# A change to a kernel

A Trainium2 kernel in raw Bass. Each change is traced through the code before it is run; then its result is given, and at the end why.

## The inputs

From the reference program:

~~~python
kernel_name = 'mk_recurrent_d1_jaxref_r4_c4e8fe'
_drawn_inputs = setup_inputs
def setup_inputs(seed: int=0):
    np.random.seed(seed)
    _w = jnp.asarray
    def _L0_attn_setup():
        import jax, jax.numpy as jnp
        import numpy as np
        B, N, E = (4, 1024, 512)
        H_DIM = 512
        HEADS = 16
        DH = H_DIM // HEADS
        LN_EPS = 1e-05
        def _heads(t):
            b, n, _ = t.shape
            return t.reshape(b, n, HEADS, DH).transpose(0, 2, 1, 3)
        def _layernorm(x, g, b):
            mu = jnp.mean(x, axis=-1, keepdims=True)
            var = jnp.mean(jnp.square(x - mu), axis=-1, keepdims=True)
            return (x - mu) * jax.lax.rsqrt(var + LN_EPS) * g + b
        key = jax.random.key(seed)
        ks = jax.random.split(key, 10)
        s = 1.0 / np.sqrt(E)
        so = 1.0 / np.sqrt(H_DIM)
        return {'x': jax.random.normal(ks[0], (B, N, E), jnp.float32), 'Wqk': jax.random.normal(ks[1], (E, H_DIM), jnp.float32) * s, 'bqk': jnp.zeros((H_DIM,), jnp.float32), 'Wv': jax.random.normal(ks[2], (E, H_DIM), jnp.float32) * s, 'bv': jnp.zeros((H_DIM,), jnp.float32), 'Wu': jax.random.normal(ks[3], (E, H_DIM), jnp.float32) * s, 'bu': jnp.zeros((H_DIM,), jnp.float32), 'Wo': jax.random.normal(ks[4], (H_DIM, E), jnp.float32) * so, 'bo': jnp.zeros((E,), jnp.float32), 'ln_g': jnp.ones((H_DIM,), jnp.float32), 'ln_b': jnp.zeros((H_DIM,), jnp.float32)}
    _L0_attn_in = _L0_attn_setup()
    def _L0_ffn_setup():
        import jax, jax.numpy as jnp
        import numpy as np
        DIM_IN = 512
        DIM_HIDDEN = 2048
        key = jax.random.key(seed)
        k_x, k_g, k_u, k_d = jax.random.split(key, 4)
        s_in = 1.0 / np.sqrt(DIM_IN)
        s_hid = 1.0 / np.sqrt(DIM_HIDDEN)
        x = jax.random.normal(k_x, (4, 512, DIM_IN), dtype=jnp.float32)
        w_gate = jax.random.uniform(k_g, (DIM_HIDDEN, DIM_IN), jnp.float32, -s_in, s_in)
        w_up = jax.random.uniform(k_u, (DIM_HIDDEN, DIM_IN), jnp.float32, -s_in, s_in)
        w_down = jax.random.uniform(k_d, (DIM_IN, DIM_HIDDEN), jnp.float32, -s_hid, s_hid)
        return {'x': x, 'w_gate': w_gate, 'w_up': w_up, 'w_down': w_down}
    _L0_ffn_in = _L0_ffn_setup()
    _d = {'L0_attn_x': _L0_attn_in['x'], 'L0_attn_Wqk': _L0_attn_in['Wqk'], 'L0_attn_bqk': _L0_attn_in['bqk'], 'L0_attn_Wv': _L0_attn_in['Wv'], 'L0_attn_bv': _L0_attn_in['bv'], 'L0_attn_Wu': _L0_attn_in['Wu'], 'L0_attn_bu': _L0_attn_in['bu'], 'L0_attn_Wo': _L0_attn_in['Wo'], 'L0_attn_bo': _L0_attn_in['bo'], 'L0_attn_ln_g': _L0_attn_in['ln_g'], 'L0_attn_ln_b': _L0_attn_in['ln_b'], 'L0_ffn_w_gate': _L0_ffn_in['w_gate'], 'L0_ffn_w_up': _L0_ffn_in['w_up'], 'L0_ffn_w_down': _L0_ffn_in['w_down']}
    _x0 = _d['L0_attn_x']
    _d['L0_attn_x'] = jax.random.normal(jax.random.fold_in(jax.random.key(seed), 1), (1, 2048, 512), dtype=_x0.dtype)
    del _x0
    return _d
def setup_inputs(seed=0):
    import zlib
    import numpy as np
    out = dict(_drawn_inputs(seed))
    spreads = {'L0_attn_bqk': (0.0, 0.458),
     'L0_attn_bv': (0.0, 0.569),
     'L0_attn_bu': (0.0, 0.8),
     'L0_attn_bo': (0.0, 0.8),
     'L0_attn_ln_g': (1.0, 0.6),
     'L0_attn_ln_b': (0.0, 0.8)}
    factors = {}
    for name, (base, spread) in spreads.items():
        noise = np.random.default_rng([zlib.crc32(name.encode()), seed]).standard_normal(out[name].shape)
        drawn = base * np.exp(spread * noise) if base else spread * noise
        out[name] = jnp.asarray(drawn.astype(out[name].dtype))
    for name, factor in factors.items():
        out[name] = (out[name] * factor).astype(out[name].dtype)
    return out
~~~

## The kernel

This version passes the check below. Parts that the changes do not touch are left out, as marked.

~~~python
from contextlib import ExitStack
import numpy as np
import concourse.bass as bass
from concourse import mybir
from concourse.alu_op_type import AluOpType as ALU
ACT = mybir.ActivationFunctionType
F32 = mybir.dt.float32
F32R = mybir.dt.float32r
P = 128
TILE = 512
EPS = 1e-5
WARM_UP, WARM_UP_X = 20, 9
# ... lines 13 to 17 left out
def build(nc, x, xT, w_in, w_down, w_v, w_o, bqk, bu, bo, ln_g, ln_b, bv, outT):
    N, D = x.shape
    NT = N // TILE
    NB = TILE // P
    NK = D // P
    NCP = w_down.shape[0]
    NG = w_in.shape[0]
    OP = 2 * P
    SLOT = N_PROD * OP
    assert D == TILE and NT == 4 and NB == 4 and NK == 4 and NG == 2 * NCP + 4
    K0, U0, GATE0 = 0, 2, 4
    LAST = 2 * NG - 1
    ctx = ExitStack()
    with ctx:
        def sb(name, shape, dt=F32):
            return ctx.enter_context(nc.sbuf_tensor(name, shape, dt))
        def sem(name):
            return ctx.enter_context(nc.semaphore(name))
        def scratch(name, shape):
            return nc.dram_tensor(name, shape, F32).ap()
        q_dram = scratch("q_dram", (NT, P, NK, TILE))
        u_dram = scratch("u_dram", (NT, P, NK, TILE))
        y_dram = scratch("y_dram", (NT, P, NK, TILE))
        g_dram = scratch("g_dram", (2, P, NK, TILE))
        xb_hi = [sb(f"xb{j}_hi", [P, NK, TILE], F32R) for j in range(2)]
        xb_lo = [sb(f"xb{j}_lo", [P, NK, TILE], F32R) for j in range(2)]
        xt_hi = sb("xt_hi", [P, 8, TILE], F32R)
        xt_lo = sb("xt_lo", [P, 8, TILE], F32R)
        wop_hi = sb("wop_hi", [P, 2 * SLOT], F32R)
        wop_lo = sb("wop_lo", [P, 2 * SLOT], F32R)
        wd_hi = sb("wd_hi", [P, 2, TILE], F32R)
        wd_lo = sb("wd_lo", [P, 2, TILE], F32R)
        h_hi = sb("h_hi", [P, 4, TILE], F32R)
        h_lo = sb("h_lo", [P, 4, TILE], F32R)
        raw = sb("raw", [P, 4, TILE])
        raw_down = sb("raw_down", [P, 2, TILE])
        wsum = sb("wsum", [P, 4, OP])
        p1 = sb("p1", [P, TILE])
        u2 = sb("u2", [P, TILE])
        u3 = sb("u3", [P, TILE])
        g = sb("g", [P, 4, TILE])
        hb = sb("hb", [P, 4, TILE])
        f = sb("f", [P, 8, TILE])
        ra = sb("ra", [P, 8, TILE])
        rb = sb("rb", [P, 8, TILE])
        kvblk = sb("kvblk", [P, NK, P])
# ... lines 64 to 71 stand in the diff
        half = sb("half", [P, NB])
        bv_all = u3
        BQK, BU, BO, LNG, LNB = range(5)
        bank = [ctx.enter_context(nc.psum_tensor(f"bank{b}", [P, TILE], F32)) for b in range(8)]
        BA, BB, BC, BD = range(4)
        consts_loaded = sem("consts_loaded")
        bv_loaded = sem("bv_loaded")
        x_loaded = [[sem(f"x{j}_loaded{b}") for b in range(NB)] for j in range(2)]
        w_loaded = [sem(f"w_loaded{j}") for j in range(2)]
# ... lines 81 to 85 left out
        xt_loaded = [sem(f"xt_loaded{t}") for t in range(NT)]
# ... lines 87 to 89 left out
        g_stored = sem("g_stored")
        y_stored = sem("y_stored")
# ... lines 92 to 102 stand in the diff
        z_normal = sem("z_normal")
        tr_ready = sem("tr_ready")
# ... lines 105 to 116 left out
        w_split = sem("w_split")
# ... lines 118 to 121 left out
        u2_done = sem("u2_done")
        u3_done = sem("u3_done")
        c11_done = sem("c11_done")
        c22_done = sem("c22_done")
        c21_done = sem("c21_done")
        c12_done = sem("c12_done")
# ... lines 128 to 142 left out
        o_ready = sem("o_ready")
# ... lines 144 to 157 left out
        def nat(i):
            return half_of(f if i < 2 else rb, i % 2)
# ... lines 160 to 169 left out
        def v_ring(p):
            return (NG + 1) * p
        def parts(r, n):
            return 4 * r + n + (r > 0) + (r > NG + 1)
# ... lines 174 to 179 left out
        def wv_of(tensor, p, k, columns=slice(0, TILE)):
            at = k * TILE if p == 0 else 2 * SLOT - (k + 1) * TILE
            return tensor[:, at + columns.start:at + columns.stop]
        V_PIECES = [[(0, slice(0, TILE)), (1, slice(0, TILE)), (2, slice(0, TILE)), (3, own), (3, spill)]
                    for own, spill in ((slice(0, OP), slice(OP, TILE)), (slice(OP, TILE), slice(0, OP)))]
        def raw_slot(r):
            return raw[:, 2 * (r % 2):2 * (r % 2) + 2, :]
        def raw_of(gamma):
            return raw_slot(ring(gamma))
        def raw_v(p, k):
            return raw_slot(v_ring(p) + k // 2)[:, k % 2, :]
# ... lines 191 to 205 left out
        def gate(p, c):
            return NG * p + GATE0 + 2 * c
        def up(p, c):
            return gate(p, c) + 1
# ... lines 210 to 214 left out
            return (4 if t == 2 else 0) + m
        def prods(gamma, n=N_PROD):
# ... lines 217 to 232 stand in the diff
                r = ring(gamma)
                sp.wait_ge(w_split, parts(r, 0) if gamma % NG == 0 else parts(r - 2, 4))
                sp.dma_start(raw_of(gamma), w_in[gamma % NG]).then_inc(w_loaded[r % 2], 16)
# ... lines 236 to 244 left out
            def store_u(p, g_):
                sp.wait_ge(u_done, 6 * p + 3 * (g_ + 1))
                sp.wait_ge(c11_done, group(p, U0 + g_) + 1)
                for j in range(2):
                    sp.dma_start(u_dram[2 * p + j][:, 2 * g_:2 * g_ + 2, :], (hb, g)[g_][:, j::2, :])\
# ... lines 250 to 257 stand in the diff
                             (cols[:, BO, :], bo), (cols[:, LNG, :], ln_g), (cols[:, LNB, :], ln_b)):
                sp.dma_start(dst, src).then_inc(consts_loaded, 16)
# ... lines 260 to 262 left out
            for p in range(2):
# ... lines 264 to 269 left out
                load_raw(gate(p, 0))
# ... lines 271 to 274 left out
                for c in range(NCP):
                    if c < NCP - 1:
# ... lines 277 to 283 stand in the diff
                        load_raw(group(1, K0 + 1))
                    load_down(NCP * p + c + 1)
                    if p == 0 and c == 1:
# ... lines 287 to 289 left out
                        load_x(2)
                        load_x(3)
                    if p == 1 and c == 0:
                        sp.wait_ge(kv_added, 1 + NT)
# ... lines 294 to 298 left out
                    if p == 1 and c % 2 == 0 and 2 <= c <= 6:
                        s = c // 2
                        sp.wait_ge(o_ready, NB * s)
# ... lines 302 to 306 left out
            sp.wait_ge(w_split, parts(ring(LAST), 4))
            sp.dma_start(raw[:, :, :], w_o).then_inc(wo_loaded, 16)
            sp.wait_ge(o_ready, NB * NT)
            sp.dma_start(y_fp32(0), y_dram[0]).then_inc(y_loaded[0], 16)
            sp.wait_ge(h_done, 3 * 2 * NCP)
            sp.wait_ge(c11_done, LAST + 1)
# ... lines 313 to 320 left out
            def store_out(t, m, done, n):
                sp.wait_ge(done, n)
# ... lines 323 to 325 left out
            sp.wait_ge(zt_ready, NK * NT)
            sp.dma_start(gate_of(1), g_dram[1]).then_inc(g_loaded[1], 16)
            sp.wait_ge(y_done, NK * NT)
# ... lines 329 to 333 left out
            for t in range(1, NT - 1):
                for m in range(NK):
                    store_out(t, m, out_done_pool, NK * t + m + 1)
            for m in range(NK):
                store_out(NT - 1, m, out_done_dve, m + 1)
# ... lines 339 to 347 stand in the diff
                if gamma >= 1:
                    pool.wait_ge(w_split, parts(ring(gamma - 1), 4))
                pool.tensor_tensor(wsum[:, 0, :], c1[:, 0:OP], c1[:, OP:2 * OP], ALU.add).then_inc(s_sum, 1)
                pool.tensor_tensor(wsum[:, 2, :], c0[:, 0:OP], c1[:, 0:OP], ALU.subtract).then_inc(s_sum, 1)
                pool.wait_ge(s_sum, 4 * gamma + 1)
                pool.tensor_tensor(wsum[:, 1, :], wsum[:, 0, :], c0[:, 0:OP], ALU.subtract).then_inc(s_sum, 1)
                pool.wait_ge(s_sum, 4 * gamma + 3)
                pool.tensor_tensor(wsum[:, 3, :], c0[:, OP:2 * OP], wsum[:, 1, :], ALU.subtract).then_inc(s_sum, 1)
            def weight_los(gamma, which=range(4)):
# ... lines 357 to 359 left out
                for n in which:
                    src, op, ops = operands[n]
                    pool.wait_ge(w_hi, parts(ring(gamma), n + 1))
                    pool.tensor_tensor(wop(wop_lo, gamma, op, ops), src, f32(wop(wop_hi, gamma, op, ops)), ALU.subtract)\
                        .then_inc(w_split, 1)
            def weights(gamma):
# ... lines 366 to 373 stand in the diff
            def down_los(C):
                for u in range(2):
                    pool.wait_ge(d_hi, 2 * C + u + 1)
                    pool.tensor_tensor(wd_lo[:, u, :], raw_down[:, u, :], f32(wd_hi[:, u, :]), ALU.subtract)\
                        .then_inc(d_split, 1)
            def token_sums(p):
                b21, b12, b22 = (two(ra, o) for o in (1, 2, 3))
                pool.wait_ge(x_copied, 2 * NB * (p + 1))
                pool.tensor_tensor(two(rb, T3), b22, b12, ALU.subtract).then_inc(t_sum_pool, 1)
                pool.wait_ge(t_sum_dve, 2 * p + 2)
                pool.tensor_tensor(two(rb, T4), b21, two(rb, T2), ALU.subtract).then_inc(t_sum_pool, 1)
            pool.memset(half[:, :], -0.5).then_inc(half_ready, 1)
            pool.memset(ident[:, :], 0.0).then_inc(ident_zeroed, 1)
            pool.wait_ge(ident_zeroed, 1)
# ... lines 388 to 395 stand in the diff
            for p in range(2):
                if p == 0:
# ... lines 398 to 405 left out
                weights(gate(p, 1))
                for c in range(1, NCP):
                    weights(up(p, c))
                    if c < NCP - 1:
                        weights(gate(p, c + 1))
                    elif p == 0:
                        token_sums(1)
                        wv_los(1)
                    down_los(NCP * p + c)
                    if p == 0 and c in (3, 5):
                        power(2 + c // 4)
                    if p == 1 and c % 2 == 1:
                        power(NT + c // 2)
            for k in range(NK):
                pool.wait_ge(wo_hi, k + 1)
                pool.tensor_tensor(wo_of(wop_lo, k), raw[:, k, :], f32(wo_of(wop_hi, k)), ALU.subtract)\
                    .then_inc(wo_split, 1)
            for t in range(NT - 1):
                pool.wait_ge(xt_loaded[t], 16)
                for m in range(NK):
                    pool.wait_ge(s_taken, NK * t + m + 1)
                    pool.tensor_tensor(residual(t)[:, m, :], gate_of(t)[:, m, :], residual(t)[:, m, :], ALU.add)\
                        .then_inc(out_done_pool, 1)
        @block.scalar
        def _(act):
            def weight_his(gamma, which=range(4)):
                if gamma > LAST:
# ... lines 433 to 441 left out
                if 0 in which:
                    act.wait_ge(w_loaded[r % 2], 16 * raw_loads(r))
# ... lines 444 to 449 left out
                if 1 in which:
# ... lines 451 to 453 left out
                if 2 in which:
# ... lines 455 to 459 left out
                if 3 in which:
# ... lines 461 to 463 left out
            def wv_his(p, which=range(5)):
                r = v_ring(p)
                for n in which:
                    k, part = V_PIECES[p][n]
                    if n in (0, 2):
                        act.wait_ge(w_loaded[(r + k // 2) % 2], 16 * (1 if p == 0 else raw_loads(r - 2 + k // 2) + 1))
                    if p == 1 and n == 0:
                        act.wait_ge(prod_done, prods(gate(0, NCP - 1)))
                    if p == 1 and n == len(V_PIECES[p]) - 1:
                        act.wait_ge(prod_done, prods(up(0, NCP - 1), 6))
                    act.activation(wv_of(wop_hi, p, k, part), raw_v(p, k)[:, part], ACT.Copy).then_inc(w_hi, 1)
# ... lines 475 to 480 left out
            def x_normals(i):
                act.wait_ge(ln_shift, i)
                for b in range(NB):
                    act.activation(nat(i)[:, b, :], nat(i)[:, b, :], ACT.Identity, bias=shift[:, b:b + 1],
                                   scale=rstd[:, b:b + 1]).then_inc(x_normal, 1)
            def x_copy(i, b):
                tokens = slice(b * P, (b + 1) * P)
                act.wait_ge(tr_ready, NB * i + b + 1)
# ... lines 489 to 496 stand in the diff
                    act.activation(xb_hi[i][:, :, tokens], half_of(ra, i)[:, :, tokens], ACT.Copy).then_inc(x_hi, 1)
            def x_op_his(which):
                for n in which:
# ... lines 500 to 502 left out
                    else:
                        act.wait_ge(x_copied, NB * NT)
# ... lines 505 to 512 left out
                        act.wait_ge(t_sum_pool, 2 * p + (1 if op == T3 else 2))
                    act.activation(two(xt_hi, op), two(rb, op), ACT.Copy).then_inc(t_hi, 1)
            def v_silus(i, blocks):
# ... lines 516 to 528 stand in the diff
                act.wait_ge(prod_done, prods(gamma, 1))
                if gamma >= 1:
                    act.wait_ge(u2_done, gamma)
                act.activation(p1[:, :], bank[BA][:, :], ACT.Copy).then_inc(p1_done, 1)
            def k_elus(p, j, meanwhile):
# ... lines 534 to 538 left out
                act.activation(kq[0][:, 2 * j, :], bank[BA][:, :], ACT.Identity, bias=cols[:, BQK, 2 * j:2 * j + 1])\
                   .then_inc(c11_done, 1)
# ... lines 541 to 544 left out
                for n, (i, done) in enumerate(((BLOCK_22, c22_done), (BLOCK_11, c11_done), (BLOCK_21, c21_done),
                                               (BLOCK_12, c12_done))):
                    if n == 3:
                        meanwhile()
                    act.wait_ge(done, gamma + 1)
# ... lines 550 to 552 left out
            def u_silus(p, j):
                gamma = group(p, U0 + j)
                home = (hb, g)[j]
                def in_place(i, done):
                    act.wait_ge(done, gamma + 1)
# ... lines 558 to 563 left out
                act.activation(home[:, BLOCK_11, :], bank[BA][:, :], ACT.Silu, bias=cols[:, BU, 2 * j:2 * j + 1])\
                   .then_inc(c11_done, 1)
                in_place(BLOCK_21, c21_done)
                in_place(BLOCK_12, c12_done)
# ... lines 568 to 576 left out
            def gate_silus(gamma):
                def in_place(i, done):
                    act.wait_ge(done, gamma + 1)
# ... lines 580 to 584 left out
                act.activation(g[:, BLOCK_11, :], bank[BA][:, :], ACT.Silu).then_inc(c11_done, 1)
                in_place(BLOCK_21, c21_done)
                in_place(BLOCK_12, c12_done)
            def h_his(C, gamma):
                if C >= 1:
                    act.wait_ge(f_ready, 8 * C)
                def rounded(i, done, n):
                    act.wait_ge(done, n)
# ... lines 593 to 608 left out
            def wo_his(ks):
                act.wait_ge(wo_loaded, 16)
                for k in ks:
                    act.wait_ge(prod_done, prods(gate(1, NCP - 1)) if k < NK - 1 else prods(LAST, 6))
                    act.activation(wo_of(wop_hi, k), raw[:, k, :], ACT.Copy).then_inc(wo_hi, 1)
            def y_his(t):
                if t < NT - 1:
                    act.wait_ge(y_loaded[t], 16)
                else:
                    act.wait_ge(y_done, NK * NT)
                act.wait_ge(prod_done, prods(LAST, (3, 5, 7, 6)[t]))
                for m in range(NK):
                    act.activation(y_part(xb_hi, xt_hi, t)[:, m, :], y_fp32(t)[:, m, :], ACT.Copy).then_inc(y_hi, 1)
            for p in range(2):
                if p == 1:
                    t_his(1)
                    for b in range(NB):
                        v_silus(2, range(b, b + 1))
                    v_silus(3, range(0, NB))
# ... lines 628 to 630 left out
                    snapshot(group(1, K0))
                else:
                    weight_his(group(0, K0), range(3, 4))
                    snapshot(group(0, K0))
                    v_silus(1, range(3, NB))
                    weight_his(group(0, K0 + 1))
                k_elus(p, 0, lambda: snapshot(group(p, K0 + 1)))
                weight_his(group(p, U0))
                k_elus(p, 1, lambda: snapshot(group(p, U0)))
# ... lines 640 to 642 left out
                snapshot(group(p, U0 + 1))
                weight_his(gate(p, 0))
                u_silus(p, 1)
                k_nats(2 * p + 1)
                snapshot(gate(p, 0))
                weight_his(up(p, 0))
                down_his(NCP * p)
                gate_silus(gate(p, 0))
                weight_his(gate(p, 1))
                snapshot(up(p, 0))
# ... lines 653 to 661 stand in the diff
                        wo_his(range(0, NK - 1))
                    else:
# ... lines 664 to 670 left out
                    snapshot(up(p, c))
# ... lines 672 to 674 left out
                    if p == 0 and c == NCP - 1:
                        x_op_his(range(1, 2))
                        wv_his(1, range(0, 4))
                        x_op_his(range(2, 3))
# ... lines 679 to 686 stand in the diff
            y_his(2)
# ... lines 688 to 722 stand in the diff
                    tokens = slice(b * P, (b + 1) * P)
                    dve.tensor_tensor(xb_lo[i][:, :, tokens], half_of(ra, i)[:, :, tokens], f32(xb_hi[i][:, :, tokens]),
                                      ALU.subtract).then_inc(x_split, 1)
            def x_op_los(n):
                j, o = ((1, 0), (0, 0), (0, 1), (1, 1))[n]
                dve.wait_ge(x_hi, 2 * NB + n + 1)
                dve.tensor_tensor(xb_lo[j][:, 2 * o:2 * o + 2, :], two(ra, 2 * j + o), f32(xb_hi[j][:, 2 * o:2 * o + 2, :]),
                                  ALU.subtract).then_inc(x_split, 1)
            def token_sums(p):
                b11, b12, b22 = (two(ra, o) for o in (0, 2, 3))
                dve.wait_ge(x_copied, 2 * NB * (p + 1))
                dve.tensor_tensor(two(rb, T1), b12, b11, ALU.subtract).then_inc(t_sum_dve, 1)
                dve.wait_ge(t_sum_dve, 2 * p + 1)
                dve.tensor_tensor(two(rb, T2), b22, two(rb, T1), ALU.subtract).then_inc(t_sum_dve, 1)
            def t_los(p, which=range(4)):
                for n in which:
                    op = (T2, T3, T1, T4)[n]
                    dve.wait_ge(t_hi, 4 * p + n + 1)
                    dve.tensor_tensor(two(xt_lo, op), two(rb, op), f32(two(xt_hi, op)), ALU.subtract).then_inc(t_split, 1)
            def v_biases(i, blocks):
                for b in blocks:
# ... lines 744 to 760 stand in the diff
            v_biases(0, range(3, NB))
            x_los(1, range(1, NB))
# ... lines 763 to 772 left out
            def u_sums(gamma, meanwhile=None):
                dve.wait_ge(p1_done, gamma + 1)
                if gamma >= 1:
                    dve.wait_ge(c12_done, gamma)
                dve.wait_ge(prod_done, prods(gamma, 2))
                dve.tensor_tensor(u2[:, :], bank[BB][:, :], p1[:, :], ALU.add).then_inc(u2_done, 1)
                if meanwhile:
                    meanwhile()
                dve.wait_ge(u2_done, gamma + 1)
                dve.wait_ge(prod_done, prods(gamma, 3))
                dve.tensor_tensor(u3[:, :], bank[BD][:, :], u2[:, :], ALU.add).then_inc(u3_done, 1)
            def c22(gamma, dst, bias=None):
                dve.wait_ge(u3_done, gamma + 1)
                dve.wait_ge(prod_done, prods(gamma, 4))
                block_sum(dst, BC, u3, bias).then_inc(c22_done, 1)
            def c21(gamma, dst, bias=None):
                dve.wait_ge(prod_done, prods(gamma, 6))
                block_sum(dst, BD, u2, bias).then_inc(c21_done, 1)
            def c12(gamma, dst, bias=None):
                dve.wait_ge(prod_done, prods(gamma, 7))
                block_sum(dst, BC, u2, bias).then_inc(c12_done, 1)
            def block_sum(dst, psum, u, bias):
                if bias is None:
                    return dve.tensor_tensor(dst, bank[psum][:, :], u[:, :], ALU.add)
                return dve.scalar_tensor_tensor(out=dst, in0=bank[psum][:, :], scalar=bias, in1=u[:, :],
                                                op0=ALU.add, op1=ALU.add)
# ... lines 799 to 828 left out
            def kv_add(t):
# ... lines 830 to 832 left out
                for j in range(P // DH):
                    own = slice(j * DH, (j + 1) * DH)
                    add = dve.tensor_tensor(kvblk[own, :, own], kvblk[own, :, own], kv[own, :, own], ALU.add)
                add.then_inc(kv_added, 1)
            def h_product(C, gamma, i):
                if i == BLOCK_11:
                    dve.wait_ge(c11_done, gamma)
                    dve.wait_ge(prod_done, prods(gamma, 5))
                    dve.tensor_tensor(hb[:, i, :], bank[BA][:, :], g[:, i, :], ALU.mult).then_inc(c11_done, 1)
                    return
                n, done = {BLOCK_22: (1, c22_done), BLOCK_21: (2, c21_done), BLOCK_12: (3, c12_done)}[i]
                dve.wait_ge(gate_done, 3 * C + n)
                dve.wait_ge(done, gamma + 1)
                dve.tensor_tensor(hb[:, i, :], hb[:, i, :], g[:, i, :], ALU.mult).then_inc(h_done, 1)
            def h_lo_part(C, n, i):
                dve.wait_ge(h_rounded, 4 * C + n)
                dve.tensor_tensor(h_lo[:, i, :], hb[:, i, :], f32(h_hi[:, i, :]), ALU.subtract).then_inc(h_split, 1)
# ... lines 850 to 891 left out
            def f_add(C, n):
                dve.wait_ge(f_ready, 8 * C + n + 1)
                source = bank[4 + n % NK][:, :]
                if C % NCP == 0:
                    dve.tensor_copy(f[:, n, :], source).then_inc(f_added, 1)
                else:
                    dve.tensor_tensor(f[:, n, :], f[:, n, :], source, ALU.add).then_inc(f_added, 1)
            def o_block(b):
                return bank[4 + b][:, :]
            def y_products(s):
                dve.wait_ge(u_loaded, 16 * (s + 1))
                for m in range(NK):
                    dve.wait_ge(zg_done, NK * s + m + 1)
                    dve.tensor_tensor(half_of(ra, 1)[:, m, :], half_of(ra, 1)[:, m, :], half_of(rb, 1)[:, m, :], ALU.mult)\
                       .then_inc(y_done, 1)
            def y_los(t, which=range(NK)):
                for m in which:
                    dve.wait_ge(y_hi, NK * t + m + 1)
                    dve.tensor_tensor(y_part(xb_lo, xt_lo, t)[:, m, :], y_fp32(t)[:, m, :],
                                      f32(y_part(xb_hi, xt_hi, t)[:, m, :]), ALU.subtract).then_inc(y_split, 1)
            def s_take(t, m):
# ... lines 913 to 917 left out
                dve.scalar_tensor_tensor(out=gate_of(t)[:, m, :], in0=bank[s_bank(t, m)][:, :],
                                         scalar=cols[:, BO, m:m + 1], in1=gate_of(t)[:, m, :],
                                         op0=ALU.add, op1=ALU.mult).then_inc(s_taken, 1)
            for p in range(2):
# ... lines 922 to 939 left out
                u_sums(gate(p, 0))
                gate_blocks(gate(p, 0))
# ... lines 942 to 944 left out
                for c in range(1, NCP):
                    C = NCP * p + c
                    u_sums(gate(p, c))
                    gate_blocks(gate(p, c))
# ... lines 949 to 959 stand in the diff
                    if C == NCP - 1:
                        up_blocks_before_v(C, up(p, c))
                    elif C == 2 * NCP - 1:
                        up_blocks_at_end(C, up(p, c))
# ... lines 964 to 970 stand in the diff
                            dve.wait_ge(zt_ready, NK * s)
                        else:
                            for j in range(2):
                                dve.wait_ge(q_stored[j], 32)
                        z_apply(NT + s, o_block, half_of(rb, 0))
            for n in range(8):
# ... lines 977 to 983 stand in the diff
                s_take(1, m)
            y_los(3)
            for m in range(NK):
                s_take(2, m)
            dve.wait_ge(xt_loaded[NT - 1], 16)
            for m in range(NK):
                s_take(NT - 1, m)
                dve.wait_ge(s_taken, NK * (NT - 1) + m + 1)
                dve.tensor_tensor(residual(NT - 1)[:, m, :], gate_of(NT - 1)[:, m, :], residual(NT - 1)[:, m, :], ALU.add)\
                   .then_inc(out_done_dve, 1)
        @block.tensor
        def _(pe):
            def product(out, w, a, first, last, onto=False):
                pe.matmul(out, w[0], a[0], start=first, stop=False, skip_group_check=onto)
                pe.matmul(out, w[0], a[1], start=False, stop=False, skip_group_check=onto)
                return pe.matmul(out, w[1], a[0], start=False, stop=last, skip_group_check=onto)
# ... lines 1000 to 1007 stand in the diff
                    elif i >= 2:
                        pe.wait_ge(f_added, 8 * (2 * i - 1) + NK + b + 1)
                    pe.wait_ge(x_normal, NB * i + b + 1)
                    for k in range(NK):
                        last = pe.transpose(out[:, k * P:(k + 1) * P], nat(i)[:, b, k * P:(k + 1) * P], ident[:, :])
                    last.then_inc(tr_ready, 1)
            def project_v(i, b):
                p, j = i // 2, i % 2
                if p == 0:
                    pe.wait_ge(x_split, NB * i + b + 1)
                else:
                    pe.wait_ge(x_split, 2 * NB + 3 + j)
                if i % 2 == 1:
                    pe.wait_ge(v_biased, NB * (i - 1) + b + 1)
                elif i == 2:
                    pe.wait_ge(f_added, 8 * (NCP - 2) + NK + b + 1)
                tokens = slice(b * P, (b + 1) * P)
                for k in range(NK):
                    if j == 0 and b == 0:
                        pe.wait_ge(w_split, parts(v_ring(p), k + 1 + k // 3))
                    last = product(bank[4 + b][:, :], (xb_hi[j][:, k, tokens], xb_lo[j][:, k, tokens]),
                                   (wv_of(wop_hi, p, k), wv_of(wop_lo, p, k)), k == 0, k == NK - 1)
# ... lines 1030 to 1037 stand in the diff
            def one_product(gamma, n, psum, op, xo, first):
                pe.wait_ge(w_split, parts(ring(gamma), (1, 2, 3, 2, 1, 4, 3)[n]))
                operand_ready(gamma, n)
                w_his, w_los = wop(wop_hi, gamma, op), wop(wop_lo, gamma, op)
                x_his, x_los = op_of(xb_hi, xt_hi, xo), op_of(xb_lo, xt_lo, xo)
                for k in range(2):
                    block = slice(k * P, (k + 1) * P)
                    done = product(bank[psum][:, :], (w_his[:, block], w_los[:, block]), (x_his[:, k, :], x_los[:, k, :]),
                                   first and k == 0, k == 1, not first)
                done.then_inc(prod_done, 1)
            def run_group(gamma):
                pe.wait_ge(c11_done, gamma)
# ... lines 1050 to 1052 left out
                one_product(gamma, 0, BA, A11, 0, True)
                pe.wait_ge(u2_done, gamma)
                one_product(gamma, 1, BB, S2, 1, True)
                pe.wait_ge(c21_done, gamma)
                one_product(gamma, 2, BD, S3, 2, True)
                pe.wait_ge(c12_done, gamma)
                one_product(gamma, 3, BC, S1, 3, True)
                pe.wait_ge(p1_done, gamma + 1)
                one_product(gamma, 4, BA, A12, 4, False)
                pe.wait_ge(u3_done, gamma + 1)
                one_product(gamma, 5, BD, A22, 5, False)
                pe.wait_ge(c22_done, gamma + 1)
                one_product(gamma, 6, BC, S4, 6, False)
            def transpose_k(t):
# ... lines 1067 to 1069 left out
                elif t == 2:
# ... lines 1071 to 1089 left out
            def project_down(C):
                c = C % NCP
                for n in range(8):
# ... lines 1093 to 1097 left out
                    elif C == NCP - 1 and n < NK:
                        pe.wait_ge(v_biased, NB * (NT - 1) + n + 1)
# ... lines 1100 to 1108 left out
                    for u in range(2):
                        i = 2 * u + t
                        block = slice(m * P, (m + 1) * P)
# ... lines 1112 to 1114 left out
            def attend(s, C):
                pe.wait_ge(kv_added, 1 + NT)
                pe.wait_ge(q_loaded, 16 * (s + 1))
                for b in range(NB):
# ... lines 1119 to 1122 left out
                    last.then_inc(o_ready, 1)
            def transpose_z(s, C):
                pe.wait_ge(z_normal, NB * (s + 1))
                for m in range(NK):
                    pe.wait_ge(f_added, 8 * C + NK + m + 1)
                    for b in range(NB):
                        last = pe.transpose(bank[4 + m][:, b * P:(b + 1) * P], half_of(rb, 0)[:, b, m * P:(m + 1) * P],
# ... lines 1130 to 1141 stand in the diff
                else:
                    pe.wait_ge(s_taken, 2 * NK)
                y = [(y_part(xb_hi, xt_hi, t)[:, k, :], y_part(xb_lo, xt_lo, t)[:, k, :]) for k in range(NK)]
                wo = [[(wo_of(wop_hi, k)[:, m * P:(m + 1) * P], wo_of(wop_lo, k)[:, m * P:(m + 1) * P])
                       for m in range(NK)] for k in range(NK)]
                if t == 0:
# ... lines 1148 to 1154 stand in the diff
                    return
                pe.wait_ge(y_split, NK * (t + 1))
                for m in range(NK):
# ... lines 1158 to 1170 stand in the diff
                run_group(group(p, U0))
                transpose_k(2 * p)
# ... lines 1173 to 1175 left out
                run_group(gate(p, 0))
                accumulate_kv(2 * p + 1)
                run_group(up(p, 0))
                for c in range(1, NCP):
                    C = NCP * p + c
                    run_group(gate(p, c))
# ... lines 1182 to 1191 left out
            transpose_z(NT - 1, 2 * NCP - 1)
            for t in range(1, NT):
# ... lines 1194 to 1231 left out
~~~

## The check

Each version is built for the chip and then run in the instruction-level simulator with its race detector on. The run must end, and the outputs must be finite and agree with the reference within bounds. A version can fail by a data race, a semaphore race, a deadlock, NaN or inf, wrong values, a read of memory that it has not written, or a refusal by the build. The simulator fills memory that was never written with NaN and refuses most reads of bytes that still belong to an earlier tile.

## Change 1, to the kernel above

~~~diff
--- before.py
+++ after.py
@@ -64,12 +64,9 @@
         cols = sb("cols", [P, 5, NK])
         ident = sb("ident", [P, P])
         stats = sb("stats", [P, NB, 6])
-        mean, mean_sum, mean_dif, dev_sum, var_in, var_out = (
-            sb(name, [P, NB]) for name in ("mean", "mean_sum", "mean_dif", "dev_sum", "var_in", "var_out"))
+        moments = sb("moments", [P, NB, 2])
         shift = sb("shift", [P, NB])
-        veps = sb("veps", [P, NB])
         rstd = sb("rstd", [P, NB])
-        half = sb("half", [P, NB])
         bv_all = u3
         BQK, BU, BO, LNG, LNB = range(5)
         bank = [ctx.enter_context(nc.psum_tensor(f"bank{b}", [P, TILE], F32)) for b in range(8)]
@@ -92,11 +89,8 @@
         out_stored = sem("out_stored")
         ident_zeroed = sem("ident_zeroed")
         ident_ready = sem("ident_ready")
-        half_ready = sem("half_ready")
         ln_stats = sem("ln_stats")
-        ln_halves = sem("ln_halves")
-        ln_terms = sem("ln_terms")
-        ln_veps = sem("ln_veps")
+        ln_moments = sem("ln_moments")
         ln_rstd = sem("ln_rstd")
         ln_shift = sem("ln_shift")
         x_normal = sem("x_normal")
@@ -217,16 +211,17 @@
             return N_PROD * gamma + n
         @block.sync
         def _(sp):
-            def load_x(i):
-                for b in range(NB):
+            def load_half_wv(r, n):
+                sp.dma_start(raw_slot(r + n), w_v[:, 2 * n:2 * n + 2, :]).then_inc(w_loaded[(r + n) % 2], 16)
+            def load_x(i, blocks=range(NB)):
+                for b in blocks:
                     sp.dma_start(nat(i)[:, b, :], x[i * TILE + b * P:i * TILE + (b + 1) * P, :])\
                       .then_inc(x_loaded[i % 2][b], 16)
-            def load_wv(p):
-                r = v_ring(p)
+            def load_wv_again():
+                r = v_ring(1)
                 for n in range(2):
-                    if p == 1:
-                        sp.wait_ge(w_split, parts(r - 2 + n, 4))
-                    sp.dma_start(raw_slot(r + n), w_v[:, 2 * n:2 * n + 2, :]).then_inc(w_loaded[(r + n) % 2], 16)
+                    sp.wait_ge(w_split, parts(r - 2 + n, 4))
+                    load_half_wv(r, n)
             def load_raw(gamma):
                 if gamma > LAST:
                     return
@@ -250,8 +245,11 @@
                       .then_inc(u_stored[g_], 16)
             def load_bv():
                 sp.dma_start(bv_all[:, :], bv.partition_broadcast(P)).then_inc(bv_loaded, 16)
-            load_x(0)
-            load_wv(0)
+            load_x(0, range(0, 1))
+            load_half_wv(0, 0)
+            load_x(0, range(1, 2))
+            load_half_wv(0, 1)
+            load_x(0, range(2, NB))
             load_bv()
             load_x(1)
             for dst, src in ((cols[:, BQK, :], bqk), (cols[:, BU, :], bu),
@@ -277,7 +275,7 @@
                         load_raw(gate(p, c + 1))
                         load_raw(up(p, c + 1))
                     elif p == 0:
-                        load_wv(1)
+                        load_wv_again()
                         load_raw(group(1, K0))
                         sp.wait_ge(c22_done, up(0, c) + 1)
                         load_bv()
@@ -339,9 +337,10 @@
             sp.wait_ge(out_stored, 16 * NK * NT)
         @block.gpsimd
         def _(pool):
-            def power(n):
-                pool.wait_ge(ln_veps, n + 1)
-                pool.tensor_tensor(rstd[:, :], veps[:, :], half[:, :], ALU.pow).then_inc(ln_rstd, 1)
+            def power(n, blocks=slice(0, NB)):
+                pool.wait_ge(ln_moments, NB * n + blocks.stop)
+                pool.tensor_scalar(rstd[:, blocks], moments[:, blocks, 1], EPS, -0.5, ALU.add, ALU.pow)\
+                    .then_inc(ln_rstd, blocks.stop - blocks.start)
             def weight_sums(gamma):
                 c0, c1 = raw_of(gamma)[:, 0, :], raw_of(gamma)[:, 1, :]
                 pool.wait_ge(w_loaded[ring(gamma) % 2], 16 * raw_loads(ring(gamma)))
@@ -366,8 +365,9 @@
                 if gamma <= LAST:
                     weight_sums(gamma)
                     weight_los(gamma)
-            def wv_los(p):
-                for n, (k, part) in enumerate(V_PIECES[p]):
+            def wv_los(p, which=range(5)):
+                for n in which:
+                    k, part = V_PIECES[p][n]
                     pool.wait_ge(w_hi, parts(v_ring(p), n + 1))
                     pool.tensor_tensor(wv_of(wop_lo, p, k, part), raw_v(p, k)[:, part], f32(wv_of(wop_hi, p, k, part)),
                                        ALU.subtract).then_inc(w_split, 1)
@@ -382,14 +382,17 @@
                 pool.tensor_tensor(two(rb, T3), b22, b12, ALU.subtract).then_inc(t_sum_pool, 1)
                 pool.wait_ge(t_sum_dve, 2 * p + 2)
                 pool.tensor_tensor(two(rb, T4), b21, two(rb, T2), ALU.subtract).then_inc(t_sum_pool, 1)
-            pool.memset(half[:, :], -0.5).then_inc(half_ready, 1)
             pool.memset(ident[:, :], 0.0).then_inc(ident_zeroed, 1)
             pool.wait_ge(ident_zeroed, 1)
             pool.affine_select(out=ident[:, :], in_=ident[:, :], compare_op=ALU.not_equal, fill=1.0,
                                base=0, pattern=[[-1, P]], channel_multiplier=1).then_inc(ident_ready, 1)
-            pool.wait_ge(half_ready, 1)
-            power(0)
-            wv_los(0)
+            power(0, slice(0, 1))
+            wv_los(0, range(0, 1))
+            power(0, slice(1, 2))
+            wv_los(0, range(1, 3))
+            power(0, slice(2, 3))
+            power(0, slice(3, 4))
+            wv_los(0, range(3, 5))
             power(1)
             weight_sums(group(0, K0))
             weight_los(group(0, K0), range(0, 3))
@@ -489,8 +492,8 @@
                 act.activation(half_of(ra, i % 2)[:, :, tokens],
                                bank[(b if i < 2 else 4 + b)][:, :].rearrange("p (k n) -> p k n", k=NK), ACT.Copy)\
                    .then_inc(x_copied, 1)
-            def x_parts(i):
-                for b in range(NB):
+            def x_parts(i, blocks=range(NB)):
+                for b in blocks:
                     tokens = slice(b * P, (b + 1) * P)
                     x_copy(i, b)
                     act.wait_ge(x_copied, NB * i + b + 1)
@@ -516,13 +519,14 @@
                 for b in blocks:
                     act.wait_ge(v_biased, NB * i + b + 1)
                     act.activation(v_home(i)[:, b, :], v_home(i)[:, b, :], ACT.Silu).then_inc(v_done, 1)
-            wv_his(0)
-            x_parts(0)
+            wv_his(0, range(0, 2))
+            x_parts(0, range(0, 1))
+            wv_his(0, range(2, 5))
+            x_parts(0, range(1, NB))
             x_normals(1)
+            x_parts(1)
             weight_his(group(0, K0), range(0, 3))
-            v_silus(0, range(0, 2))
-            x_parts(1)
-            v_silus(0, range(2, NB))
+            v_silus(0, range(0, NB))
             t_his(0)
             v_silus(1, range(0, 3))
             def snapshot(gamma):
@@ -653,9 +657,11 @@
                 h_his(NCP * p, up(p, 0))
                 for c in range(1, NCP):
                     C = NCP * p + c
+                    snapshot(gate(p, c))
                     weight_his(up(p, c))
-                    snapshot(gate(p, c))
                     gate_silus(gate(p, c))
+                    if p == 0 and c in (4, 6):
+                        x_normals(c // 2)
                     if c < NCP - 1:
                         weight_his(gate(p, c + 1))
                     elif p == 1:
@@ -679,8 +685,6 @@
                         wv_his(1, range(4, 5))
                         x_op_his(range(3, 4))
                     h_his(C, up(p, c))
-                    if p == 0 and c in (3, 5):
-                        x_normals(2 + c // 4)
             y_his(1)
             zgs(NT - 1)
             f_silus(1)
@@ -688,35 +692,40 @@
             y_his(3)
         @block.vector
         def _(dve):
-            def ln_stats_of(n, source, arrived):
+            def ln_block(b, source):
+                dve.bn_stats(stats[:, b, :], source).then_inc(ln_stats, 1)
+            def ln_moments_of(n, b):
+                dve.wait_ge(ln_stats, NB * n + b + 1)
+                dve.bn_aggr(moments[:, b, :], stats[:, b, :]).then_inc(ln_moments, 1)
+            def ln_scale_of(n, source, arrived):
                 for b in range(NB):
                     arrived(b)
-                    dve.bn_stats(stats[:, b, :], source(b)).then_inc(ln_stats, 1)
-                mean_e, dev_e, mean_o, dev_o = (stats[:, :, i] for i in (1, 2, 4, 5))
-                dve.wait_ge(ln_stats, NB * (n + 1))
-                dve.tensor_tensor(mean_sum[:, :], mean_e, mean_o, ALU.add).then_inc(ln_halves, 1)
-                dve.tensor_tensor(mean_dif[:, :], mean_e, mean_o, ALU.subtract).then_inc(ln_halves, 1)
-                dve.tensor_tensor(dev_sum[:, :], dev_e, dev_o, ALU.add).then_inc(ln_halves, 1)
-                dve.wait_ge(ln_halves, 3 * (n + 1))
-                dve.tensor_scalar(mean[:, :], mean_sum[:, :], 0.5, None, ALU.mult).then_inc(ln_terms, 1)
-                dve.tensor_scalar(var_in[:, :], dev_sum[:, :], 1.0 / D, EPS, ALU.mult, ALU.add).then_inc(ln_terms, 1)
-                dve.scalar_tensor_tensor(out=var_out[:, :], in0=mean_dif[:, :], scalar=0.25, in1=mean_dif[:, :],
-                                         op0=ALU.mult, op1=ALU.mult).then_inc(ln_terms, 1)
-                dve.wait_ge(ln_terms, 3 * (n + 1))
-                dve.tensor_tensor(veps[:, :], var_in[:, :], var_out[:, :], ALU.add).then_inc(ln_veps, 1)
+                    ln_block(b, source(b))
+                for b in range(NB):
+                    ln_moments_of(n, b)
             def z_apply(n, source, dst):
-                dve.wait_ge(ln_rstd, n + 1)
+                dve.wait_ge(ln_rstd, NB * (n + 1))
                 for b in range(NB):
-                    dve.tensor_scalar(dst[:, b, :], source(b), mean[:, b:b + 1], rstd[:, b:b + 1],
+                    dve.tensor_scalar(dst[:, b, :], source(b), moments[:, b, 0:1], rstd[:, b:b + 1],
                                       ALU.subtract, ALU.mult).then_inc(z_normal, 1)
-            def x_stats(i):
-                if i >= 2:
-                    dve.wait_ge(x_normal, NB * i)
-                ln_stats_of(i, lambda b: nat(i)[:, b, :], lambda b: dve.wait_ge(x_loaded[i % 2][b], 16 * (i // 2 + 1)))
-            def x_shift(i):
-                dve.wait_ge(ln_rstd, i + 1)
-                dve.scalar_tensor_tensor(out=shift[:, :], in0=mean[:, :], scalar=-1.0, in1=rstd[:, :],
+            def x_shift(n, blocks):
+                dve.wait_ge(ln_rstd, NB * n + blocks.stop)
+                dve.scalar_tensor_tensor(out=shift[:, blocks], in0=moments[:, blocks, 0], scalar=-1.0, in1=rstd[:, blocks],
                                          op0=ALU.mult, op1=ALU.mult).then_inc(ln_shift, 1)
+            def x_scale_of(i):
+                dve.wait_ge(x_normal, NB * i)
+                ln_scale_of(i, lambda b: nat(i)[:, b, :],
+                            lambda b: dve.wait_ge(x_loaded[i % 2][b], 16 * (i // 2 + 1)))
+            def x_moments(i, b):
+                dve.wait_ge(x_loaded[i][b], 16)
+                if i == 1:
+                    dve.wait_ge(x_normal, NB)
+                ln_block(b, nat(i)[:, b, :])
+                ln_moments_of(i, b)
+            def x_normal_block(b):
+                dve.wait_ge(ln_rstd, b + 1)
+                dve.tensor_scalar(nat(0)[:, b, :], nat(0)[:, b, :], moments[:, b, 0:1], rstd[:, b:b + 1],
+                                  ALU.subtract, ALU.mult).then_inc(x_normal, 1)
             def x_los(i, blocks):
                 for b in blocks:
                     dve.wait_ge(x_hi, NB * i + b + 1)
@@ -744,17 +753,23 @@
                     dve.wait_ge(v_ready, NB * i + b + 1)
                     dve.tensor_tensor(v_home(i)[:, b, :], bank[4 + b][:, :], bv_all[:, :], ALU.add).then_inc(v_biased, 1)
             dve.memset(kvblk[:, :, :], 0.0).then_inc(kv_added, 1)
-            x_stats(0)
-            dve.wait_ge(ln_rstd, 1)
-            for b in range(NB):
-                dve.tensor_scalar(nat(0)[:, b, :], nat(0)[:, b, :], mean[:, b:b + 1], rstd[:, b:b + 1],
-                                  ALU.subtract, ALU.mult).then_inc(x_normal, 1)
-            x_los(0, range(0, 2))
-            dve.wait_ge(x_normal, NB)
-            x_stats(1)
+            x_moments(0, 0)
+            x_normal_block(0)
+            x_moments(0, 1)
+            x_los(0, range(0, 1))
+            x_normal_block(1)
+            x_moments(0, 2)
+            x_moments(0, 3)
+            x_normal_block(2)
+            x_los(0, range(1, 2))
+            x_normal_block(3)
+            x_moments(1, 0)
+            x_moments(1, 1)
             x_los(0, range(2, 3))
-            x_shift(1)
+            x_moments(1, 2)
+            x_moments(1, 3)
             x_los(0, range(3, NB))
+            x_shift(1, slice(0, NB))
             dve.wait_ge(bv_loaded, 16)
             v_biases(0, range(0, 3))
             x_los(1, range(0, 1))
@@ -949,11 +964,11 @@
                     for n in range(8):
                         f_add(C - 1, n)
                     if p == 0 and c in (3, 5):
-                        x_stats(2 + c // 4)
+                        x_scale_of(2 + c // 4)
                     if p == 0 and c == NCP - 1:
                         token_sums(1)
                     if p == 1 and c % 2 == 1:
-                        ln_stats_of(NT + c // 2, o_block, lambda b: dve.wait_ge(o_ready, NB * (c // 2) + b + 1))
+                        ln_scale_of(NT + c // 2, o_block, lambda b: dve.wait_ge(o_ready, NB * (c // 2) + b + 1))
                     if p == 1 and c % 2 == 0:
                         y_products(c // 2 - 1)
                     u_sums(up(p, c))
@@ -964,7 +979,7 @@
                     else:
                         up_blocks(C, up(p, c))
                     if p == 0 and c in (3, 5):
-                        x_shift(2 + c // 4)
+                        x_shift(2 + c // 4, slice(0, NB))
                     if p == 1 and c % 2 == 1:
                         s = c // 2
                         if s >= 1:
@@ -977,7 +992,8 @@
                 f_add(2 * NCP - 1, n)
                 if n < NK:
                     s_take(0, n)
-            y_los(1)
+                else:
+                    y_los(1, range(n - NK, n - NK + 1))
             y_products(NT - 1)
             y_los(2)
             for m in range(NK):
@@ -1000,8 +1016,8 @@
             def keep_warm(products):
                 for _ in range(products):
                     pe.matmul(bank[7][:, 0:P], ident[:, :], ident[:, :], start=True, stop=True)
-            def transpose_x(i):
-                for b in range(NB):
+            def transpose_x(i, blocks=range(NB)):
+                for b in blocks:
                     out = bank[(b if i < 2 else 4 + b)]
                     if i == 1:
                         pe.wait_ge(x_copied, b + 1)
@@ -1030,8 +1046,6 @@
                 last.then_inc(v_ready, 1)
             pe.wait_ge(ident_ready, 1)
             keep_warm(WARM_UP)
-            transpose_x(0)
-            keep_warm(WARM_UP_X)
             def operand_ready(gamma, n):
                 if gamma % NG == K0:
                     pe.wait_ge(t_split, 4 * (gamma // NG) + (0, 1, 2, 3, 3, 4, 4)[n])
@@ -1130,12 +1144,7 @@
                                             ident[:, :])
                     last.then_inc(zt_ready, 1)
             def project_out(t):
-                if t == 0:
-                    pe.wait_ge(c11_done, LAST + 1)
-                    pe.wait_ge(u2_done, LAST + 1)
-                    pe.wait_ge(c21_done, LAST + 1)
-                    pe.wait_ge(c12_done, LAST + 1)
-                elif t == 1:
+                if t == 1:
                     pe.wait_ge(s_taken, NK)
                 elif t == 2:
                     pe.wait_ge(zg_done, NK * NT)
@@ -1148,7 +1157,9 @@
                     for k in range(NK):
                         pe.wait_ge(wo_split, k + 1)
                         pe.wait_ge(y_split, k + 1)
-                        for m in range(NK):
+                        for m, done in ((BA, c11_done), (BB, u2_done), (BD, c21_done), (BC, c12_done)):
+                            if k == 0:
+                                pe.wait_ge(done, LAST + 1)
                             last = product(bank[s_bank(t, m)][:, :], wo[k][m], y[k], k == 0, k == NK - 1)
                             if k == NK - 1:
                                 last.then_inc(s_ready, 1)
@@ -1158,13 +1169,24 @@
                     for k in range(NK):
                         last = product(bank[s_bank(t, m)][:, :], wo[k][m], y[k], k == 0, k == NK - 1)
                     last.then_inc(s_ready, 1)
+            transpose_x(0, range(0, 1))
+            keep_warm(WARM_UP_X)
+            transpose_x(0, range(1, 2))
+            project_v(0, 0)
+            transpose_x(0, range(2, 3))
+            project_v(0, 1)
+            transpose_x(0, range(3, NB))
+            project_v(0, 2)
+            transpose_x(1, range(0, 2))
+            project_v(0, 3)
+            transpose_x(1, range(2, NB))
+            for b in range(NB):
+                project_v(1, b)
             for p in range(2):
-                for i in (2 * p, 2 * p + 1):
-                    for b in range(NB):
-                        if i == 0 and b == NB - 1:
-                            transpose_x(1)
-                        project_v(i, b)
                 if p == 1:
+                    for i in (2, 3):
+                        for b in range(NB):
+                            project_v(i, b)
                     project_down(NCP - 1)
                 run_group(group(p, K0))
                 run_group(group(p, K0 + 1))
~~~

### Trace

1. The diff, in order.
 - Statistics buffers `mean`…`veps`, `half` become `moments` [P, NB, 2]; semaphores `half_ready`, `ln_halves`, `ln_terms`, `ln_veps` go and `ln_moments` comes.
 - SP interleaves tile 0's x blocks with the halves of `w_v`; `load_wv` splits into `load_half_wv` and `load_wv_again`.
 - Pool: `power(n, blocks)` is a `tensor_scalar` add/pow that increments `ln_rstd` by the block count; `wv_los` is cut into ranges.
 - ACT: `wv_his`, `x_parts`, `v_silus` reordered; `snapshot(gate)` moves before `weight_his(up)`; `x_normals(2)` and `(3)` move to c = 4, 6.
 - DVE: `bn_aggr`, per-block prologue, `x_scale_of`, `y_los(1)` inside the last `f_add` loop.
 - PE: prologue interleaved; `project_out(0)` visits banks in order BA, BB, BD, BC with its waits inside.

2. Removed names. `half` was read only by the old `power`; `mean` and `veps` had readers in `z_apply`, `x_shift`, `power` and the old DVE prologue's loop over tile 0, all rewritten. `bn_aggr` takes six statistics per block and gives mean and variance, which matches `moments[:, b, 0:1]` and `moments[:, blocks, 1]`. (var + EPS)^-0.5 is the old value. All operands are in SBUF, so Pool may use them. The Trainium skill speaks of compute semaphores stepping by 1; an increment of 4 from one instruction is a small builder risk.

3. Who writes `moments` and `stats` before each read? `ln_moments_of(n, b)` waits `ln_stats` for 4n+b+1. `power(0, slice(0,1))` waits `ln_moments` 1 and raises `ln_rstd` to 1; `x_normal_block(0)` waits 1. For n = 1, `ln_moments` 8 and `ln_rstd` 8, which `x_shift(1)` waits for. `z_apply(NT)` waits 4·5 = 20, reached by `power(4)`; the last, n = 7, waits 32. Counts agree.

4. Can tile 1's moments overwrite tile 0's early? `x_moments(1, b)` waits `x_normal` 4, so all four normalisations have finished. `x_scale_of(2)` waits 8 and `x_scale_of(3)` waits 12, so ACT has read `rstd` and `shift`. In the z phase Pool's write of `rstd` follows `ln_moments`, raised by DVE after the previous `z_apply` on its FIFO queue. Closed.

5. Prologue, run as a deadlock question.
 - DVE: moments(0,0), Pool power to 1, normal block 0, moments(0,1), then `x_los(0,0)` waits `x_hi` 1. PE transposes block 0 on `x_normal` 1, and ACT reaches `x_parts(0,0)` after two `wv_his` that need only `w_loaded[0]` 16.
 - Pool: w_hi 1, power 2, w_hi 2 and 3. ACT supplies w_hi 3 after `x_parts(0,0)`. Then power 3 and 4 need `ln_moments` 4, which DVE gives after `ln_rstd` 2. Then w_hi 4 and 5 give `w_split` 5.
 - PE `project_v(0,0)` waits `x_split` 1 and `w_split` 1, 2, 3, 5 (k = 3: 4+1). Nothing before `w_split` 5 needs a transpose behind `project_v(0,0)`: block 2's transpose is needed only by `x_hi` 3.
 - `project_v(0,2)` needs `x_split` 3, after moments(1,0) and (1,1), which need `x_normal` 4 from `x_normal_block(3)`. That one needs `x_hi` 2, and block 1 was transposed before `project_v(0,0)`. Closed.

6. Tile 1. `transpose_x(1, 0:2)` waits `x_normal` 5 and 6, so ACT must pass `ln_shift` 1. `x_shift(1)` follows `x_los(0,3)`, waiting `x_hi` 4, from the transpose of block 3, issued earlier on PE. `ln_rstd` 8 needs only `ln_moments` 8. `project_v(1,0)` needs `v_biased` 1 and `x_split` 5; `x_parts(1)` now directly follows `x_normals(1)`. `v_silus(0)` through block 3 needs `v_biased` 4, from `v_ready` 4, already issued. No cycle.

7. PSUM in that stretch. Transposes write banks 0 to 3, reused for tile 1 only after `x_copied` b+1. V uses banks 4 to 7, reused after `v_biased`. `keep_warm` in bank 7 ends before `project_v(0,3)`, on the same PE queue. No two engines meet in a bank.

8. Weight ring. `load_raw(K0)` waits `w_split` 5, so both wv halves are consumed. ACT runs `weight_his(K0, 0:3)` later than before; Pool reaches its K0 sums after `power(1)`, which needs none of it. Fine.

9. `snapshot(gate(p,c))` before `weight_his(up(p,c))`. It needs product 0 of gate c, whose weights were rounded one iteration earlier. Pool handles `weights(gate(p,c))` before `weights(up(p,c))`. No dependence on the later call.

10. `x_normals(2)` at c = 4. `ln_shift` 2 comes at the end of DVE's c = 3. PE's `transpose_x(2)` waits `f_added` 8·3+4+b+1 = 29 and up, made after `gate_blocks(gate(0,4))`, so it stands after gate 4 on PE; ACT has `x_normals(2)` before `snapshot(up)`. DVE's `x_scale_of(3)` at c = 5 waits `x_normal` 12, already made. Same pattern at c = 6. Closed.

11. `project_out(0)`. Banks are visited 0, 1, 3, 2, and for k = 3 each raises `s_ready`. Does `s_take(0,2)`, if it waits `s_ready` 3, read bank 2 before its last product? The wait is among left-out lines. In the DVE loop each `s_take(0, n)` follows `f_add(15, n)`, which waits `f_ready` 120+n+1. If `project_down(15)` stands after `project_out(0)` on PE, matmuls completing in order close this. The place of those calls is left out. Printed signs favour that order: `y_his(0)` becomes possible at `prods(LAST, 3)`, and `project_out(0)` waits for the group banks to drain, waits that would be idle behind a projection needing all of h. With the opposite order `f_add`'s wait on `f_ready` would not cover bank 2's last product.

12. The new waits themselves: bank 0 waits `c11_done`, 1 `u2_done`, 3 `c21_done`, 2 `c12_done`, matching who reads each bank last (BA by `h_product`, BB by `u_sums`, BD by `c21`, BC by `c12`). Correct per bank.

13. `y_los(1, m)` inside the loop at n = 4..7 waits `y_hi` 4+m+1. ACT's `y_his(1)` directly follows the last `h_his`, and needs `y_loaded[1]`, whose SP load follows `h_done` and `c11_done`; the exact lines are left out. The printed wait on `zt_ready` stands after it. No printed cycle.

14. Weighing. Every printed count and order closes. The riskiest new access is `s_take(0,2)` on bank 2, closed by `f_add`'s wait on `f_ready` provided the last down projection follows `project_out(0)`. The forecast is a pass, with a data race there as the main alternative.

Verdict before the run: it passes the check (chance of passing: 72 in 100).

### Result

The version was refused by the build.

~~~text
AssertionError: tensor_scalar on nc.gpsimd: op0=add and op1=pow must each be one of bypass, add, subtract, mult, max, min, is_equal, is_gt, is_ge, is_le, is_lt, the Pool engine's TENSOR_SCALAR op set (neuron-cc: NCC_IXCG966 "Instruction engine check failed (Pool)"; a bit-vector op pair is a Vector-engine-only form there, NCC_IBIR766). not_equal and the bit-vector ops run on nc.vector.tensor_scalar; divide, pow, mod and abs_max on neither engine's tensor_scalar
  line 1250, in kernel: build(nc, **args, outT=outT)
  line 338, in build: @block.gpsimd
  line 389, in _: power(0, slice(0, 1))
  line 342, in power: pool.tensor_scalar(rstd[:, blocks], moments[:, blocks, 1], EPS, -0.5, ALU.add, ALU.pow)\
~~~

## Trying a fix

The build refuses `pool.tensor_scalar` in `power`, reached from `power(0, slice(0, 1))`: `op0=add` is in the Pool engine's TENSOR_SCALAR set, but `op1=pow` is not, and the message says pow is on neither engine's `tensor_scalar`. Change 1 set this off by fusing EPS and the power into one instruction and removing `half`. The passing kernel raised `veps` to `half` with Pool's `tensor_tensor`. The repair must supply that form, an EPS addition before it, and a semaphore wait between the two. Moving the fused form to Vector would not help. The addition can stay on Pool and be done in `rstd`, so `moments` and the per-block prologue stay. Every `power` call goes through this one helper. One pow per block also replaces the compute increment of 4 that step 2 called a risk.

~~~diff
--- before.py
+++ after.py
@@ -68,4 +68,5 @@
         shift = sb("shift", [P, NB])
         rstd = sb("rstd", [P, NB])
+        half = sb("half", [P, NB])
         bv_all = u3
         BQK, BU, BO, LNG, LNB = range(5)
@@ -91,5 +92,7 @@
         ident_ready = sem("ident_ready")
         ln_stats = sem("ln_stats")
+        half_ready = sem("half_ready")
         ln_moments = sem("ln_moments")
+        ln_veps = sem("ln_veps")
         ln_rstd = sem("ln_rstd")
         ln_shift = sem("ln_shift")
@@ -340,6 +343,8 @@
             def power(n, blocks=slice(0, NB)):
                 pool.wait_ge(ln_moments, NB * n + blocks.stop)
-                pool.tensor_scalar(rstd[:, blocks], moments[:, blocks, 1], EPS, -0.5, ALU.add, ALU.pow)\
-                    .then_inc(ln_rstd, blocks.stop - blocks.start)
+                pool.tensor_scalar(rstd[:, blocks], moments[:, blocks, 1], EPS, None, ALU.add).then_inc(ln_veps, 1)
+                pool.wait_ge(ln_veps, n + blocks.stop - (NB if n else 0) + (NB if n else 0))
+                for b in range(blocks.start, blocks.stop):
+                    pool.tensor_tensor(rstd[:, b:b + 1], rstd[:, b:b + 1], half[:, b:b + 1], ALU.pow).then_inc(ln_rstd, 1)
             def weight_sums(gamma):
                 c0, c1 = raw_of(gamma)[:, 0, :], raw_of(gamma)[:, 1, :]
@@ -383,8 +388,10 @@
                 pool.wait_ge(t_sum_dve, 2 * p + 2)
                 pool.tensor_tensor(two(rb, T4), b21, two(rb, T2), ALU.subtract).then_inc(t_sum_pool, 1)
+            pool.memset(half[:, :], -0.5).then_inc(half_ready, 1)
             pool.memset(ident[:, :], 0.0).then_inc(ident_zeroed, 1)
             pool.wait_ge(ident_zeroed, 1)
             pool.affine_select(out=ident[:, :], in_=ident[:, :], compare_op=ALU.not_equal, fill=1.0,
                                base=0, pattern=[[-1, P]], channel_multiplier=1).then_inc(ident_ready, 1)
+            pool.wait_ge(half_ready, 1)
             power(0, slice(0, 1))
             wv_los(0, range(0, 1))
~~~

Pool now adds with `tensor_scalar` and takes the power with the `tensor_tensor` form that passed before. `ln_veps` rises once per call: 1 to 4 for tile 0, then `n + NB`, so `n + blocks.stop` matches. `ln_rstd` still gains one per block. The early EPS write of `rstd` stands behind the same `ln_moments` wait. The main risks are `bn_aggr` itself and step 11's bank 2 order, both hidden by the refusal. Chance of passing: 77 in 100.

The patched version deadlocked.

~~~text
DeadlockException: Deadlock detected!
simulate(): machine quiescent with 22 timeline(s) still parked — deadlock:
  core 0 I-1116: parked on SemWait { wait: SyncWait { sync_type: semaphore, id: 190, ant_name: Some("s_taken"), wait_mode: sem_ge_imm, wait_value: Some(1), wait_reg: None }, receive_overhead_ns: 35 }
  core 0 I-1118: parked on DeviceAcquire { device: Engine { engine: Pool, component: WAIT_STAGE }, role: OTHER, parts: DeviceParts { mask: 65535, mode: 0 } }
  core 0 I-1120: parked on DeviceAcquire { device: Engine { engine: Pool, component: WAIT_STAGE }, role: OTHER, parts: DeviceParts { mask: 65535, mode: 0 } }
  core 0 I-1122: parked on DeviceAcquire { device: Engine { engine: Pool, component: WAIT_STAGE }, role: OTHER, parts: DeviceParts { mask: 65535, mode: 0 } }
[cut]
~~~

### A second try, on top of the first

The first fault is gone: the kernel builds and Pool reaches its last loop. What shows is a second slip of change 1, hidden by the refusal. Pool is parked on `s_taken` 1, the wait before its first residual add. `s_taken` rises only in `s_take`, and `s_take(0, 0)` takes its bank from `project_out(0)`. Change 1 removed the `t == 0` branch there and turned `elif t == 1` into `if t == 1`. So t = 0 now falls into the final `else` and PE waits for `s_taken` 2 * NK = 8, counts raised only from what PE has yet to compute. That closes the cycle; the rest of the message is cut. The repair must limit that wait to t = 3, keeping the per-bank waits. The redundant terms in the first try's `ln_veps` wait are removed too, without changing its value.

~~~diff
--- before.py
+++ after.py
@@ -344,5 +344,5 @@
                 pool.wait_ge(ln_moments, NB * n + blocks.stop)
                 pool.tensor_scalar(rstd[:, blocks], moments[:, blocks, 1], EPS, None, ALU.add).then_inc(ln_veps, 1)
-                pool.wait_ge(ln_veps, n + blocks.stop - (NB if n else 0) + (NB if n else 0))
+                pool.wait_ge(ln_veps, n + blocks.stop)
                 for b in range(blocks.start, blocks.stop):
                     pool.tensor_tensor(rstd[:, b:b + 1], rstd[:, b:b + 1], half[:, b:b + 1], ALU.pow).then_inc(ln_rstd, 1)
@@ -1156,5 +1156,5 @@
                 elif t == 2:
                     pe.wait_ge(zg_done, NK * NT)
-                else:
+                elif t == NT - 1:
                     pe.wait_ge(s_taken, 2 * NK)
                 y = [(y_part(xb_hi, xt_hi, t)[:, k, :], y_part(xb_lo, xt_lo, t)[:, k, :]) for k in range(NK)]
~~~

With t = 0 outside the last branch, `project_out(0)` meets only `wo_split`, `y_split` and its four per-bank waits. It then raises `s_ready`, and `s_take(0, 0)` can raise `s_taken`. Tiles 1 to 3 keep their waits. What remains open is `y_los(1)` inside the `f_add` loop, which needs `y_hi` while PE still needs `f_added`, and the order on bank 2 from step 11. Both rest on left-out lines, and both look likely to hold. Chance of passing: 85 in 100.

The patched version passed the check.

The run confirms both mends together: the build accepts Pool's `tensor_tensor` power and `project_out(0)` no longer waits for `s_taken` 8. It was not run on a chip. The patch cures both faults and keeps the rest of the change. It gives up the fused power: a full `power` call is now one add, a wait and four single-block pows. The run does not show that the per-block split of the increment was needed; no version shown tests an increment of 4.

## Why change 1 failed

The deciding rule comes from the message: on Pool, each of the two ops of a `tensor_scalar` must be in that instruction's own op set, whatever memory the operands lie in. Before the change, the power was a different instruction, a `tensor_tensor` with its exponent in a tile, and that form protected it.

The second fault follows a rule of the code itself. When the first branch of an `if`/`elif`/`else` chain is deleted, its case goes on to the next branch that takes it. In `project_out`, t = 0 matches neither `t == 1` nor `t == 2`, so it took the wait meant for t = 3. A projection must not wait for counts that its own result has to raise: `s_take(0, m)` gives at most 4, and the next 4 need `project_out(1)`, which stands later on the same PE queue. The old `t == 0` branch, with its four waits on the last group, kept t = 0 out of the `else`.

On a chip. The build refuses this version, so no program exists and nothing reaches a chip.

The trace in hindsight. Step 2 went wrong. It closed the new Pool instruction with "All operands are in SBUF, so Pool may use them", checking memory and never whether `tensor_scalar` on that engine takes `ALU.pow`. The removed lines were the hint: a whole tile `half`, a memset and a semaphore existed only to hold the constant -0.5 for a `tensor_tensor`, which an immediate would have made pointless if it were allowed.

Steps 11 and 12 missed the second fault, which the run of the first try showed as a deadlock. The printed hunk shows the `t == 0` branch deleted, and the `else` with its wait stands just below it in the kernel listing. Step 12 matched the new per-bank waits to the last reader of each bank, which holds, but did not ask which old branch t = 0 now enters. Step 14's "Every printed count and order closes" is false for the same reason. The forecast of the first try did not name this fault either. The patched version passes with the per-bank waits and the `y_los(1)` loop as the change wrote them, so the risks weighed in steps 11 and 13 did not come about.

To carry over. When a change puts a Pool operation into `tensor_scalar`, check each ALU op against that instruction's own op set, and ask why the old code spent a tile on a constant. When a branch is deleted from an `if`/`elif`/`else` chain, trace which branch its case now enters.
